# A change to a kernel

A Trainium2 kernel in raw Bass. Each change is traced through the code before it is run; then its result is given, and at the end why.

## The inputs

From the reference program:

~~~python
kernel_name = 'mk_dlrm_tower_d1_rec_r8_3c3762'
~~~

The reference program's inputs, by name, type and shape:

~~~text
r_dense_features: float32 [2048, 128]
ids: int32 [2048, 26]
tbl_0: float32 [125000, 128]
tbl_1: float32 [1250, 128]
tbl_2: float32 [1250, 128]
tbl_3: float32 [1250, 128]
tbl_4: float32 [1250, 128]
tbl_5: float32 [12500, 128]
tbl_6: float32 [1000, 128]
tbl_7: float32 [12500, 128]
tbl_8: float32 [1000, 128]
tbl_9: float32 [1250, 128]
tbl_10: float32 [1000, 128]
tbl_11: float32 [1000, 128]
tbl_12: float32 [12500, 128]
tbl_13: float32 [1250, 128]
tbl_14: float32 [12500, 128]
tbl_15: float32 [12500, 128]
tbl_16: float32 [12500, 128]
tbl_17: float32 [1000, 128]
tbl_18: float32 [1250, 128]
tbl_19: float32 [1000, 128]
tbl_20: float32 [12500, 128]
tbl_21: float32 [1000, 128]
tbl_22: float32 [12500, 128]
tbl_23: float32 [1250, 128]
tbl_24: float32 [1250, 128]
tbl_25: float32 [1000, 128]
W_top1: float32 [607, 512]
b_top1: float32 [512]
W_top2: float32 [512, 256]
b_top2: float32 [256]
W_top3: float32 [256, 1]
~~~

## The kernel

This version passes the check below.

~~~python
from contextlib import ExitStack
import concourse.bass as bass
from concourse import mybir
BATCH, TABLES, D = 2048, 26, 128
HALF, TILE, SPG = 256, 128, 4
JT = TILE // SPG
GPH = HALF // SPG
NHALF = BATCH // HALF
SLOTS = TABLES + 1
COLS = TABLES
ROWS = 32
PAIRS = TABLES * (TABLES + 1) // 2
FCH = 3
FK = PAIRS // FCH
H1, H2 = 512, 256
M1, M2 = H1 // 128, H2 // 128
HOT_ROWS = 1000
HOT_CH = 8
HOT_K = HOT_ROWS // HOT_CH
HOT = [6, 8, 10, 11, 17, 19, 21]
GATHERED = [t for t in range(TABLES) if t not in HOT]
ORDER = GATHERED + HOT
NG, NH = len(GATHERED), len(HOT)
TGROUPS = [list(range(a, min(a + 4, NG))) for a in range(0, NG, 4)]
GR = len(TGROUPS)
GB = JT // 4
UNITS = 2
HB = (NH + 1) // 2
RAW = 3
BACK, PAIR, LAYER1, LAYER2, LAYER3, USES = 0, 7, 9, 11, 12, 13
DRAINS = "vavavav" "vv" "aa" "a" "v"
def drained_before(i):
    return DRAINS[:i].count("v"), DRAINS[:i].count("a")
def width(c):
    return TABLES - c
def first_pair(c):
    return sum(width(i) for i in range(c))
def build(nc, ids_tiles, ids_hot, dense_t, tables, w1_dense, w1_pairs, b1, w2, b2, w3, y):
    fp32, f32r, i32 = mybir.dt.float32, mybir.dt.float32r, mybir.dt.int32
    ALU, ACT = mybir.AluOpType, mybir.ActivationFunctionType
    ctx = ExitStack()
    with ctx:
        def sb(name, shape, dt=fp32):
            return ctx.enter_context(nc.sbuf_tensor(name, shape, dt))
        def sem(name):
            return ctx.enter_context(nc.semaphore(name))
        ids_sb = sb("ids_sb", [128, 2 * NHALF + 2, TABLES], i32)
        index = sb("index", [128, 2, TABLES], i32)
        ids_cast = sb("ids_cast", [128, NH * HALF], i32)
        dense = sb("dense", [D, HALF])
        dense_hi, dense_lo = sb("dense_hi", [D, HALF], f32r), sb("dense_lo", [D, HALF], f32r)
        emb = sb("emb", [128, 2, NG * D])
        embT = sb("embT", [D, 2, JT, SPG, ROWS])
        onehot = sb("onehot", [128, UNITS, HOT_CH, HALF], f32r)
        hot_hi = sb("hot_hi", [HOT_K, NH, HOT_CH * D], f32r)
        hot_lo = sb("hot_lo", [HOT_K, NH, HOT_CH * D], f32r)
        row_id = sb("row_id", [128, HOT_CH])
        row_id_i = sb("row_id_i", [128, HOT_CH], i32)
        dots = sb("dots", [128, COLS, GPH])
        pairs_all = sb("pairs", [128, SPG, PAIRS])
        pairs = pairs_all[0:GPH, :, :]
        pairs_hi, pairs_lo = sb("pairs_hi", [FK, FCH, HALF], f32r), sb("pairs_lo", [FK, FCH, HALF], f32r)
        w1d_hi, w1d_lo = sb("w1d_hi", [128, H1], f32r), sb("w1d_lo", [128, H1], f32r)
        w1p_hi, w1p_lo = sb("w1p_hi", [FK, FCH * H1], f32r), sb("w1p_lo", [FK, FCH * H1], f32r)
        w2_hi, w2_lo = sb("w2_hi", [128, M1 * H2], f32r), sb("w2_lo", [128, M1 * H2], f32r)
        w3s = sb("w3s", [128, M2])
        b1s = sb("b1s", [128, M1])
        b2s = sb("b2s", [128, M2])
        h1 = sb("h1", [128, M1 * HALF])
        h1_hi, h1_lo = sb("h1_hi", [128, M1 * HALF], f32r), sb("h1_lo", [128, M1 * HALF], f32r)
        h2 = sb("h2", [128, M2, HALF])
        ys = sb("ys", [128, NHALF * 2])
        ident = sb("ident", [128, 128])
        scrap = sb("scrap", [1, 4])
        raw = [dots[:, :, :].rearrange("p c g -> p (c g)"), pairs_all[:, :, :].rearrange("p s f -> p (s f)"), h1]
        def bank(name):
            return ctx.enter_context(nc.psum_tensor(name, [128, 512], fp32))
        turn_ps = [bank(f"turn_ps{i}") for i in range(2)]
        hot_ps = [bank(f"hot_ps{i}") for i in range(2)]
        dots_ps = [bank(f"dots_ps{i}") for i in range(2)]
        misc_ps = [bank(f"misc_ps{i}") for i in range(2)]
        s_ids, s_out = sem("s_ids"), sem("s_out")
        s_consts = sem("s_consts")
        s_dense = sem("s_dense")
        s_cast = [sem(f"s_cast{i}") for i in range(2)]
        s_raw = [sem(f"s_raw{i}") for i in range(RAW)]
        s_fold = sem("s_fold")
        s_ident, s_rowid, s_rowid_f = sem("s_ident"), sem("s_rowid"), sem("s_rowid_f")
        split_hi, split_lo = sem("split_hi"), sem("split_lo")
        index_ready = [sem(f"index_ready{t}") for t in range(2)]
        gathered = [sem(f"gathered{t}") for t in range(2)]
        turn_full = sem("turn_full")
        turned = sem("turned")
        dense_in = sem("dense_in")
        dense_split_hi, dense_split = sem("dense_split_hi"), sem("dense_split")
        onehot_ready, hot_done = sem("onehot_ready"), sem("hot_done")
        hot_in = sem("hot_in")
        dots_full = sem("dots_full")
        dots_v, dots_a = sem("dots_v"), sem("dots_a")
        misc_full = sem("misc_full")
        misc_v, misc_a = sem("misc_v"), sem("misc_a")
        pairs_hi_ready = sem("pairs_hi_ready")
        h1_hi_ready, h1_ready = sem("h1_hi_ready"), sem("h1_ready")
        block = ctx.enter_context(nc.Block())
        def rows(slot, first, count):
            return embT[:, slot, :, :, first:first + count]
        def dots_part(t, b, s):
            at = t * JT + 4 * b
            return dots[32 * s:32 * s + 32, :, at:at + 4]
        def dots_bank(b, s):
            v = dots_ps[b % 2][32 * s:32 * s + 32, :].rearrange("p (g c) -> p c g", g=4)
            return v[:, s * 32:s * 32 + COLS, :]
        jobs = [(n % RAW, HOT_K, HOT_CH * D, hot_hi[:, n, :], hot_lo[:, n, :]) for n in range(NH)]
        jobs.append((2, 128, M1 * H2, w2_hi[:, :], w2_lo[:, :]))
        jobs.append((1, FK, 2 * H1, w1p_hi[:, 0:2 * H1], w1p_lo[:, 0:2 * H1]))
        jobs.append((2, FK, H1, w1p_hi[:, 2 * H1:3 * H1], w1p_lo[:, 2 * H1:3 * H1]))
        jobs.append((1, 128, H1, w1d_hi[:, :], w1d_lo[:, :]))
        NJ, FOLD = len(jobs), len(jobs) - 1
        def staged(eng, j):
            slot, parts, size = jobs[j][:3]
            eng.wait_ge(s_raw[slot], 16 * sum(job[0] == slot for job in jobs[:j + 1]))
            if j == FOLD:
                eng.wait_ge(s_fold, 1)
            return raw[slot][0:parts, 0:size]
        @block.sync
        def _(sp):
            def load_cast(part, half):
                a, b = (0, UNITS * HALF) if part == 0 else (UNITS * HALF, NH * HALF)
                src = ids_hot[bass.ds(half, 1), a:b]
                sp.dma_start(ids_cast[:, a:b], bass.AP(src.tensor, src.offset, [[0, 128], [1, b - a]]))\
                  .then_inc(s_cast[part], 16)
            def load_dense(half):
                sp.dma_start(dense[:, :], dense_t[bass.ds(half, 1), :, :].rearrange("a d n -> d (a n)"))\
                  .then_inc(s_dense, 16)
            sources = [tables[t].rearrange("(p c) d -> p (c d)", c=HOT_CH) for t in HOT]
            sources.append(w2.rearrange("(a p) n -> p a n", p=128))
            sources.append(w1_pairs[0:2 * FK, :].rearrange("(a p) n -> p a n", a=2))
            sources.append(w1_pairs[2 * FK:3 * FK, :])
            sources.append(w1_dense.rearrange("(a p) n -> p a n", a=2))
            def load_job(j):
                slot, parts, size = jobs[j][:3]
                before = [i for i in range(j) if jobs[i][0] == slot]
                if before:
                    sp.wait_ge(split_lo, before[-1] + 1)
                if j == NH:
                    sp.wait_ge(split_lo, NH)
                if j == FOLD:
                    size = 2 * H1
                out = raw[slot][0:parts, 0:size]
                if len(sources[j].shape) == 3:
                    out = out.rearrange("p (a n) -> p a n", a=sources[j].shape[1])
                sp.dma_start(out, sources[j]).then_inc(s_raw[slot], 16)
            sp.dma_start(ids_sb[:, 0:2 * NHALF, :], ids_tiles).then_inc(s_ids, 16)
            load_cast(0, 0)
            load_job(0)
            load_job(1)
            load_cast(1, 0)
            load_job(2)
            load_dense(0)
            sp.dma_start(w3s[:, :], w3).then_inc(s_consts, 16)
            sp.dma_start(b1s[:, :], b1).then_inc(s_consts, 16)
            sp.dma_start(b2s[:, :], b2).then_inc(s_consts, 16)
            for j in range(3, NH):
                load_job(j)
                if j == 3:
                    sp.wait_ge(onehot_ready, UNITS)
                    load_cast(0, 1)
            for j in range(NH, NJ):
                load_job(j)
            with sp.Fori(0, NHALF) as k:
                sp.wait_ge(onehot_ready, NH * (k + 1))
                load_cast(1, k + 1)
                sp.wait_ge(dense_split, k + 1)
                load_dense(k + 1)
                sp.wait_ge(onehot_ready, NH * (k + 1) + UNITS)
                load_cast(0, k + 2)
            sp.wait_ge(misc_v, DRAINS.count("v") * NHALF + 1)
            sp.dma_start(y, ys[:, :]).then_inc(s_out, 16)
            sp.wait_ge(s_out, 16)
            sp.wait_ge(s_cast[0], 16 * (NHALF + 2))
            sp.wait_ge(s_cast[1], 16 * (NHALF + 1))
            sp.wait_ge(s_dense, 16 * (NHALF + 1))
        @block.gpsimd
        def _(pool):
            pool.iota(row_id_i[:, :], [[1, HOT_CH]], base=0, channel_multiplier=HOT_CH).then_inc(s_rowid, 1)
            pool.memset(ident[:, :], 0.0).then_inc(s_ident, 1)
            pool.wait_ge(s_ident, 1)
            pool.affine_select(out=ident[:, :], in_=ident[:, :], compare_op=ALU.not_equal, fill=1.0,
                               base=0, pattern=[[-1, 128]], channel_multiplier=1).then_inc(s_ident, 1)
            with pool.Fori(0, NHALF) as k:
                for t in range(2):
                    pool.wait_ge(index_ready[t], k + 1)
                    pool.nop(nofuse=True)
                    for n, table in enumerate(GATHERED):
                        pool.indirect_dma_start(
                            emb[:, t, n * D:(n + 1) * D], None, tables[table],
                            bass.IndirectOffsetOnAxis(index[:, t, table:table + 1], 0)).then_inc(gathered[t], 16)
        @block.tensor
        def _(pe):
            def hot(k, n, first):
                b = n // 2
                if n % 2 == 0:
                    pe.wait_ge(hot_in, HB * k + b + 1)
                if first:
                    pe.wait_ge(split_lo, n + 1)
                pe.wait_ge(onehot_ready, NH * k + n + 1)
                out = hot_ps[b % 2][:, (n % 2) * HALF:(n % 2 + 1) * HALF]
                for c in range(HOT_CH):
                    for part in (hot_hi, hot_lo):
                        mm = nc.tensor.matmul(out, part[:, n, c * D:(c + 1) * D],
                                              onehot[0:HOT_K, n % UNITS, c, :],
                                              start=(c == 0 and part is hot_hi),
                                              stop=(c == HOT_CH - 1 and part is hot_lo))
                mm.then_inc(hot_done, 1)
            def turn(k, t, first, last):
                if first == 0:
                    pe.wait_ge(gathered[t], 16 * NG * (k + 1))
                for g, group in list(enumerate(TGROUPS))[first:last]:
                    u = t * GR + g
                    pe.wait_ge(turned, 2 * GR * k + u + 1)
                    for m, n in enumerate(group):
                        mm = nc.tensor.transpose(turn_ps[u % 2][:, m * 128:(m + 1) * 128],
                                                 emb[:, t, n * D:(n + 1) * D], ident[:, :])
                    mm.then_inc(turn_full, 1)
            def gram(k, t):
                pe.wait_ge(turned, 2 * GR * k + GR * (t + 1) + 2)
                pe.wait_ge(dense_in, k + 1)
                pe.wait_ge(hot_in, HB * (k + 1) + 2)
                for b in range(GB):
                    u = t * GB + b
                    pe.wait_ge(dots_v, 2 * GB * k + u + 1)
                    pe.wait_ge(dots_a, 2 * GB * k + u + 1)
                    for m in range(4):
                        group = embT[:, t, 4 * b + m, :, :]
                        out = dots_ps[b % 2][:, m * 128:(m + 1) * 128].rearrange("p (s c) -> p s c", s=SPG)
                        mm = nc.tensor.matmul(out[:, :, 0:COLS], group.rearrange("d s r -> d (s r)"),
                                              group[:, :, 0:COLS], start=True, stop=True)
                    mm.then_inc(dots_full, 1)
            def misc_bank(q, i):
                before = USES - 1 if i == 0 else USES - 2 if i == 1 else i - 2
                done = drained_before(before + 1)
                at = 1 if DRAINS[before] == "a" else 0
                n = DRAINS.count(DRAINS[before])
                pe.wait_ge((misc_v, misc_a)[at], n * q + (1 if i < 2 else done[at] + 1))
                return misc_ps[i % 2]
            def misc_drained(q, i):
                done = drained_before(i)
                pe.wait_ge(misc_v, DRAINS.count("v") * q + done[0] + 1)
                pe.wait_ge(misc_a, DRAINS.count("a") * q + done[1] + 1)
            def back(q, i):
                if i == 0:
                    pe.wait_ge(dots_v, 2 * GB * (q + 1) + 2)
                    pe.wait_ge(dots_a, 2 * GB * (q + 1) + 2)
                ps = misc_bank(q, BACK + i)
                pe.nop(nofuse=True)
                for m, c in enumerate(range(4 * i, min(4 * i + 4, COLS))):
                    mm = nc.tensor.transpose(ps[0:GPH, m * 128:(m + 1) * 128], dots[:, c, :], ident[:, :])
                mm.then_inc(misc_full, 1)
            def pair(q, i):
                if i == 0:
                    misc_drained(q, PAIR)
                ps = misc_bank(q, PAIR + i)
                pe.nop(nofuse=True)
                for f in range(2 * i, min(2 * i + 2, FCH)):
                    for s in range(SPG):
                        at = f % 2 * HALF + s * GPH
                        mm = nc.tensor.transpose(ps[0:FK, at:at + GPH], pairs[:, s, f * FK:(f + 1) * FK],
                                                 ident[0:GPH, 0:GPH])
                mm.then_inc(misc_full, 1)
            def split_product(out, chunks):
                terms = [term for w_hi, w_lo, x_hi, x_lo in chunks for term in ((w_hi, x_hi), (w_hi, x_lo), (w_lo, x_hi))]
                for n, (w, x) in enumerate(terms):
                    mm = nc.tensor.matmul(out, w, x, start=(n == 0), stop=(n == len(terms) - 1))
                return mm
            def layer1(q, i):
                if i == 0:
                    misc_drained(q, LAYER1)
                    pe.wait_ge(split_lo, NJ)
                    pe.wait_ge(dense_split, q + 1)
                ps = misc_bank(q, LAYER1 + i)
                for m in (2 * i, 2 * i + 1):
                    cols = slice(m * 128, (m + 1) * 128)
                    chunks = [(w1d_hi[:, cols], w1d_lo[:, cols], dense_hi[:, :], dense_lo[:, :])]
                    for f in range(FCH):
                        cols = slice(f * H1 + m * 128, f * H1 + (m + 1) * 128)
                        chunks.append((w1p_hi[:, cols], w1p_lo[:, cols], pairs_hi[:, f, :], pairs_lo[:, f, :]))
                    mm = split_product(ps[:, m % 2 * HALF:(m % 2 + 1) * HALF], chunks)
                mm.then_inc(misc_full, 1)
            def layer2(q, m):
                if m == 0:
                    pe.wait_ge(h1_ready, 2 * (q + 1))
                    misc_bank(q, LAYER2)
                ps = misc_ps[LAYER2 % 2]
                chunks = []
                for c in range(M1):
                    cols, x = slice(c * H2 + m * 128, c * H2 + (m + 1) * 128), slice(c * HALF, (c + 1) * HALF)
                    chunks.append((w2_hi[:, cols], w2_lo[:, cols], h1_hi[:, x], h1_lo[:, x]))
                mm = split_product(ps[:, m * HALF:(m + 1) * HALF], chunks)
                if m == M2 - 1:
                    mm.then_inc(misc_full, 1)
            def layer3(q):
                misc_drained(q, LAYER3)
                ps = misc_bank(q, LAYER3)
                for a in range(2):
                    for c in range(M2):
                        mm = nc.tensor.matmul(ps[:, a:a + 1], h2[:, c, a * 128:(a + 1) * 128], w3s[:, c:c + 1],
                                              start=(c == 0), stop=(c == M2 - 1))
                mm.then_inc(misc_full, 1)
            def half(k, first):
                q = None if first else k - 1
                for n in range(4):
                    hot(k, n, first)
                    if not first:
                        for i in range(2 * n, min(2 * n + 2, PAIR)):
                            back(q, i)
                turn(k, 0, 0, 2)
                hot(k, 4, first)
                turn(k, 0, 2, 4)
                if not first:
                    pair(q, 0)
                hot(k, 5, first)
                turn(k, 0, 4, GR)
                if not first:
                    pair(q, 1)
                if NH > 6:
                    hot(k, 6, first)
                if not first:
                    layer1(q, 0)
                if NH > 7:
                    hot(k, 7, first)
                if not first:
                    layer1(q, 1)
                gram(k, 0)
                turn(k, 1, 0, 2)
                if not first:
                    layer2(q, 0)
                turn(k, 1, 2, GR)
                if not first:
                    layer2(q, 1)
                gram(k, 1)
                if not first:
                    layer3(q)
            pe.wait_ge(s_ident, 2)
            half(0, True)
            pe.wait_ge(s_consts, 48)
            with pe.Fori(1, NHALF) as k:
                half(k, False)
            q = NHALF - 1
            for i in range(PAIR):
                back(q, i)
            for i in range(2):
                pair(q, i)
            for i in range(2):
                layer1(q, i)
            for m in range(M2):
                layer2(q, m)
            layer3(q)
        def misc_wait(eng, q, i):
            eng.wait_ge(misc_full, USES * q + i + 1)
        def back_out(eng, copy, q, i):
            misc_wait(eng, q, i)
            for m, c in enumerate(range(4 * i, min(4 * i + 4, COLS))):
                v = misc_ps[i % 2][0:GPH, m * 128:(m + 1) * 128].rearrange("g (s r) -> g s r", s=SPG)
                at = first_pair(c)
                last = copy(pairs[:, :, at:at + width(c)], v[:, :, c + 1:c + 1 + width(c)])
            last.then_inc(misc_v if DRAINS[i] == "v" else misc_a, 1)
        def pair_bank(i):
            w = (min(2 * i + 2, FCH) - 2 * i) * HALF
            return slice(2 * i * HALF, 2 * i * HALF + w), misc_ps[(PAIR + i) % 2][0:FK, 0:w]
        @block.scalar
        def _(act):
            def copy(out, in_):
                return nc.scalar.activation(out, in_, ACT.Copy)
            def split(j):
                data = staged(act, j)
                copy(jobs[j][3], data).then_inc(split_hi, 1)
            def hot_out(k, b):
                w = min(2, NH - 2 * b)
                act.wait_ge(hot_done, NH * k + 2 * b + w)
                for t in range(2):
                    v = hot_ps[b % 2][:, 0:w * HALF].rearrange("d (f t j s) -> d t j s f", f=w, t=2, j=JT)
                    out = copy(rows(t, 1 + NG + 2 * b, w), v[:, t])
                out.then_inc(hot_in, 1)
            def turn_out(k, t, first, last):
                for g, group in list(enumerate(TGROUPS))[first:last]:
                    u = t * GR + g
                    act.wait_ge(turn_full, 2 * GR * k + u + 1)
                    w = len(group)
                    v = turn_ps[u % 2][:, 0:w * 128].rearrange("d (f s j) -> d j s f", f=w, s=SPG)
                    copy(rows(t, 1 + group[0], w), v).then_inc(turned, 1)
            def dots_out(k, t, between={}):
                for b in range(GB):
                    if b in between:
                        between[b]()
                    act.wait_ge(dots_full, 2 * GB * k + t * GB + b + 1)
                    for s in (2, 3):
                        out = copy(dots_part(t, b, s), dots_bank(b, s))
                    out.then_inc(dots_a, 1)
            def pair_hi(q, i):
                misc_wait(act, q, PAIR + i)
                at, ps = pair_bank(i)
                copy(pairs_hi[:, :, :].rearrange("p f n -> p (f n)")[:, at], ps).then_inc(pairs_hi_ready, 1)
            def layer1_out(q, i):
                misc_wait(act, q, LAYER1 + i)
                for m in (2 * i, 2 * i + 1):
                    out = nc.scalar.activation(h1[:, m * HALF:(m + 1) * HALF],
                                               misc_ps[(LAYER1 + i) % 2][:, m % 2 * HALF:(m % 2 + 1) * HALF],
                                               ACT.Relu, bias=b1s[:, m:m + 1])
                out.then_inc(misc_a, 1)
            def layer1_hi(q, i):
                act.wait_ge(misc_a, DRAINS.count("a") * q + drained_before(LAYER1 + i + 1)[1] + 1)
                part = slice(2 * i * HALF, (2 * i + 2) * HALF)
                copy(h1_hi[:, part], h1[:, part]).then_inc(h1_hi_ready, 1)
            def layer2_out(q):
                misc_wait(act, q, LAYER2)
                for m in range(M2):
                    out = nc.scalar.activation(h2[:, m, :], misc_ps[LAYER2 % 2][:, m * HALF:(m + 1) * HALF],
                                               ACT.Relu, bias=b2s[:, m:m + 1])
                out.then_inc(misc_a, 1)
            def dense_hi_out(k):
                act.wait_ge(s_dense, 16 * (k + 1))
                copy(dense_hi[:, :], dense[:, :]).then_inc(dense_split_hi, 1)
            def half(k, first):
                q = None if first else k - 1
                for n in range(4):
                    if n % 2:
                        hot_out(k, n // 2)
                    if not first and 2 * n + 1 < PAIR:
                        back_out(act, copy, q, 2 * n + 1)
                turn_out(k, 0, 0, 4)
                if not first:
                    pair_hi(q, 0)
                turn_out(k, 0, 4, GR)
                hot_out(k, 2)
                if not first:
                    pair_hi(q, 1)
                if NH == 7:
                    hot_out(k, 3)
                if not first:
                    layer1_out(q, 0)
                    layer1_hi(q, 0)
                if NH == 8:
                    hot_out(k, 3)
                if not first:
                    layer1_out(q, 1)
                if first:
                    act.wait_ge(split_lo, NH)
                dots_out(k, 0, {1: lambda: first or layer1_hi(q, 1), 2: lambda: dense_hi_out(k)})
                if first:
                    for j in range(NH, NJ):
                        split(j)
                turn_out(k, 1, 0, GR)
                if not first:
                    layer2_out(q)
                dots_out(k, 1)
            for j in range(NH):
                split(j)
            act.wait_ge(s_consts, 48)
            half(0, True)
            with act.Fori(1, NHALF) as k:
                half(k, False)
            q = NHALF - 1
            for i in range(1, PAIR, 2):
                back_out(act, copy, q, i)
            for i in range(2):
                pair_hi(q, i)
            for i in range(2):
                layer1_out(q, i)
                layer1_hi(q, i)
            layer2_out(q)
        @block.vector
        def _(dve):
            def copy(out, in_):
                return nc.vector.tensor_copy(out, in_)
            def rest(out, full, high):
                return nc.vector.tensor_tensor(out, full, high, ALU.subtract)
            def split(j):
                data = staged(dve, j)
                dve.wait_ge(split_hi, j + 1)
                rest(jobs[j][4], data, jobs[j][3]).then_inc(split_lo, 1)
            def stage(t, tile):
                copy(index[:, t, :], ids_sb[:, bass.ds(tile, 1), :].rearrange("p a f -> p (a f)"))\
                    .then_inc(index_ready[t], 1)
            def stage_next(k, t):
                dve.wait_ge(turn_full, 2 * GR * k + GR * (t + 1))
                stage(t, 2 * k + t + 2)
            def one_hot(n, chunks=range(HOT_CH)):
                ids = ids_cast[0:HOT_K, n * HALF:(n + 1) * HALF]
                for c in chunks:
                    out = nc.vector.tensor_scalar(onehot[0:HOT_K, n % UNITS, c, :], ids, row_id[0:HOT_K, c:c + 1], None,
                                                  ALU.is_equal)
                if c == HOT_CH - 1:
                    out.then_inc(onehot_ready, 1)
            def one_hot_again(k, n):
                dve.wait_ge(hot_done, NH * k + n - UNITS + 1)
                one_hot(n)
            def dense_rows(k):
                dve.wait_ge(s_dense, 16 * (k + 1))
                for t in range(2):
                    v = dense[:, :].rearrange("d (s t j) -> d t j s", s=SPG, t=2)
                    out = copy(rows(t, 0, 1).rearrange("d j s r -> d j (s r)"), v[:, t])
                out.then_inc(dense_in, 1)
            def dots_out(k, t, ahead=False, between=None):
                for b in range(GB):
                    if between and b == 2:
                        between()
                    dve.wait_ge(dots_full, 2 * GB * k + t * GB + b + 1)
                    for s in (0, 1):
                        out = copy(dots_part(t, b, s), dots_bank(b, s))
                    out.then_inc(dots_v, 1)
                    if ahead:
                        if b == 0:
                            dve.wait_ge(hot_done, NH * (k + 1))
                        step = UNITS * HOT_CH // GB
                        one_hot(b * step // HOT_CH, range(b * step % HOT_CH, b * step % HOT_CH + step))
            def pair_lo(q, i):
                dve.wait_ge(pairs_hi_ready, 2 * q + i + 1)
                at, ps = pair_bank(i)
                rest(pairs_lo[:, :, :].rearrange("p f n -> p (f n)")[:, at], ps,
                     pairs_hi[:, :, :].rearrange("p f n -> p (f n)")[:, at]).then_inc(misc_v, 1)
            def h1_lo_out(q, i):
                dve.wait_ge(h1_hi_ready, 2 * q + i + 1)
                part = slice(2 * i * HALF, (2 * i + 2) * HALF)
                rest(h1_lo[:, part], h1[:, part], h1_hi[:, part]).then_inc(h1_ready, 1)
            def result(q):
                misc_wait(dve, q, LAYER3)
                copy(ys[:, bass.ds(2 * q, 2)], misc_ps[LAYER3 % 2][:, 0:2]).then_inc(misc_v, 1)
            def half(k, first):
                q = None if first else k - 1
                dense_rows(k)
                for n in range(2, 6):
                    if first:
                        split(n)
                    else:
                        back_out(dve, copy, q, 2 * n - 4)
                    one_hot_again(k, n)
                for n in (6, 7):
                    if first and n < NH:
                        split(n)
                    if n == 6 and n < NH:
                        one_hot_again(k, n)
                    if not first:
                        pair_lo(q, n - 6)
                    if n == 6:
                        stage_next(k, 0)
                    elif n < NH:
                        one_hot_again(k, n)
                if not first:
                    h1_lo_out(q, 0)
                dve.wait_ge(s_cast[0], 16 * (k + 2))
                def low_parts():
                    if not first:
                        h1_lo_out(q, 1)
                    dve.wait_ge(dense_split_hi, k + 1)
                    rest(dense_lo[:, :], dense[:, :], dense_hi[:, :]).then_inc(dense_split, 1)
                dots_out(k, 0, between=low_parts)
                if first:
                    for j in range(NH, NJ):
                        if j == FOLD:
                            dve.wait_ge(s_raw[jobs[j][0]], 16 * sum(job[0] == jobs[j][0] for job in jobs))
                            v = raw[jobs[j][0]]
                            nc.vector.tensor_tensor(v[:, 0:H1], v[:, 0:H1], v[:, H1:2 * H1], ALU.add).then_inc(s_fold, 1)
                        split(j)
                stage_next(k, 1)
                dots_out(k, 1, ahead=True)
                if not first:
                    result(q)
            nc.vector.memset(rows(0, SLOTS, ROWS - SLOTS), 0.0).then_inc(turned, 2)
            nc.vector.memset(rows(1, SLOTS, ROWS - SLOTS), 0.0).then_inc(hot_in, 2)
            nc.vector.memset(ids_sb[:, 2 * NHALF:, :], 0).then_inc(dots_v, 2)
            nc.vector.memset(scrap[:, 0:1], 0.0).then_inc(dots_a, 2)
            nc.vector.memset(scrap[:, 1:2], 0.0).then_inc(misc_v, 1)
            nc.vector.memset(scrap[:, 2:3], 0.0).then_inc(misc_a, 1)
            dve.wait_ge(s_ids, 16)
            for t in range(2):
                stage(t, t)
            dve.wait_ge(s_rowid, 1)
            copy(row_id[:, :], row_id_i[:, :]).then_inc(s_rowid_f, 1)
            dve.wait_ge(s_rowid_f, 1)
            dve.wait_ge(s_cast[0], 16)
            for n in range(UNITS):
                one_hot(n)
                split(n)
            dve.wait_ge(s_cast[1], 16)
            half(0, True)
            with dve.Fori(1, NHALF) as k:
                dve.wait_ge(s_cast[1], 16 * (k + 1))
                half(k, False)
            q = NHALF - 1
            for i in range(0, PAIR, 2):
                back_out(dve, copy, q, i)
            for i in range(2):
                pair_lo(q, i)
            for i in range(2):
                h1_lo_out(q, i)
            result(q)
def kernel(**inputs):
    import numpy as _np
    import concourse.bacc as _bacc
    from concourse import mybir as _mybir
    from concourse.bass_utils import run_bass_kernel_spmd as _run
    a = {name: _np.asarray(v) for name, v in inputs.items()}
    perm = []
    for c in range(COLS):
        for r in range(c + 1, SLOTS):
            if c == 0:
                perm.append(D + ORDER[r - 1])
            else:
                f, g = sorted((ORDER[c - 1], ORDER[r - 1]))
                perm.append(D + TABLES + f * (TABLES - 1) - f * (f - 1) // 2 + g - f - 1)
    w1 = a["W_top1"]
    ids = a["ids"].reshape(NHALF // 2, SPG, 2, 2, JT, TABLES)
    ids_tiles = ids.transpose(1, 4, 0, 2, 3, 5).reshape(TILE, 2 * NHALF, TABLES)
    ids_hot = ids[..., HOT].transpose(0, 2, 5, 3, 4, 1).reshape(NHALF, NH * HALF)
    dense = a["r_dense_features"].reshape(NHALF // 2, SPG, 2, GPH, D).transpose(0, 2, 4, 1, 3).reshape(NHALF, D, HALF)
    arrays = {
        "ids_tiles": ids_tiles,
        "ids_hot": _np.concatenate([ids_hot, ids_hot[:2]]),
        "dense_t": _np.concatenate([dense, dense[:1]]),
        "w1_dense": _np.concatenate([w1[:D], w1[-D:]]),
        "w1_pairs": w1[perm],
        "b1": a["b_top1"].reshape(-1, 128).T,
        "w2": a["W_top2"],
        "b2": a["b_top2"].reshape(-1, 128).T,
        "w3": a["W_top3"].reshape(-1, 128).T,
    }
    arrays.update({f"tbl_{t}": a[f"tbl_{t}"] for t in range(TABLES)})
    nc = _bacc.Bacc("TRN2", target_bir_lowering=False, num_devices=1)
    h = {}
    for name in arrays:
        arrays[name] = _np.ascontiguousarray(arrays[name])
        h[name] = nc.dram_tensor(name, arrays[name].shape, _mybir.dt.from_np(arrays[name].dtype), kind="ExternalInput").ap()
    y = nc.dram_tensor("y", (128, NHALF * 2), _mybir.dt.float32, kind="ExternalOutput").ap()
    build(nc, h["ids_tiles"], h["ids_hot"], h["dense_t"], [h[f"tbl_{t}"] for t in range(TABLES)], h["w1_dense"],
          h["w1_pairs"], h["b1"], h["w2"], h["b2"], h["w3"], y)
    r = _run(nc, [arrays], core_ids=[0])
    out = r.results[0]["y"].reshape(2, GPH, NHALF // 2, 2, 2)
    return _np.ascontiguousarray(out.transpose(2, 4, 0, 3, 1)).reshape(BATCH, 1)
~~~

## The check

Each version is built for the chip and then run in the instruction-level simulator with its race detector on. The run must end, and the outputs must be finite and agree with the reference within bounds. A version can fail by a data race, a semaphore race, a deadlock, NaN or inf, wrong values, a read of memory that it has not written, or a refusal by the build. The simulator fills memory that was never written with NaN and refuses most reads of bytes that still belong to an earlier tile.

## Change 1, to the kernel above

~~~diff
--- before.py
+++ after.py
@@ -10,8 +10,12 @@
 COLS = TABLES
 ROWS = 32
 PAIRS = TABLES * (TABLES + 1) // 2
+CPAIRS = COLS // 2
+MERGED = sum(TABLES - 1 - c for c in range(0, COLS, 2))
+REST = MERGED - 128
+POS = 128 + 64
 FCH = 3
-FK = PAIRS // FCH
+FK = [128, 128, 64 + REST]
 H1, H2 = 512, 256
 M1, M2 = H1 // 128, H2 // 128
 HOT_ROWS = 1000
@@ -27,14 +31,14 @@
 UNITS = 2
 HB = (NH + 1) // 2
 RAW = 3
-BACK, PAIR, LAYER1, LAYER2, LAYER3, USES = 0, 7, 9, 11, 12, 13
-DRAINS = "vavavav" "vv" "aa" "a" "v"
+BACK, PAIR, LAYER1, LAYER2, LAYER3, USES = 0, 4, 6, 8, 9, 10
+DRAINS = "vava" "vv" "aa" "a" "v"
 def drained_before(i):
     return DRAINS[:i].count("v"), DRAINS[:i].count("a")
-def width(c):
-    return TABLES - c
-def first_pair(c):
-    return sum(width(i) for i in range(c))
+def width(cp):
+    return TABLES - 1 - 2 * cp
+def first_merged(cp):
+    return sum(width(i) for i in range(cp))
 def build(nc, ids_tiles, ids_hot, dense_t, tables, w1_dense, w1_pairs, b1, w2, b2, w3, y):
     fp32, f32r, i32 = mybir.dt.float32, mybir.dt.float32r, mybir.dt.int32
     ALU, ACT = mybir.AluOpType, mybir.ActivationFunctionType
@@ -57,11 +61,11 @@
         row_id = sb("row_id", [128, HOT_CH])
         row_id_i = sb("row_id_i", [128, HOT_CH], i32)
         dots = sb("dots", [128, COLS, GPH])
-        pairs_all = sb("pairs", [128, SPG, PAIRS])
-        pairs = pairs_all[0:GPH, :, :]
-        pairs_hi, pairs_lo = sb("pairs_hi", [FK, FCH, HALF], f32r), sb("pairs_lo", [FK, FCH, HALF], f32r)
+        pairs_all = sb("pairs_all", [128, HOT_CH * D])
+        pairs = pairs_all[:, 0:SPG * POS].rearrange("p (s f) -> p s f", s=SPG)
+        pairs_hi, pairs_lo = sb("pairs_hi", [128, FCH, HALF], f32r), sb("pairs_lo", [128, FCH, HALF], f32r)
         w1d_hi, w1d_lo = sb("w1d_hi", [128, H1], f32r), sb("w1d_lo", [128, H1], f32r)
-        w1p_hi, w1p_lo = sb("w1p_hi", [FK, FCH * H1], f32r), sb("w1p_lo", [FK, FCH * H1], f32r)
+        w1p_hi, w1p_lo = sb("w1p_hi", [128, FCH * H1], f32r), sb("w1p_lo", [128, FCH * H1], f32r)
         w2_hi, w2_lo = sb("w2_hi", [128, M1 * H2], f32r), sb("w2_lo", [128, M1 * H2], f32r)
         w3s = sb("w3s", [128, M2])
         b1s = sb("b1s", [128, M1])
@@ -72,7 +76,7 @@
         ys = sb("ys", [128, NHALF * 2])
         ident = sb("ident", [128, 128])
         scrap = sb("scrap", [1, 4])
-        raw = [dots[:, :, :].rearrange("p c g -> p (c g)"), pairs_all[:, :, :].rearrange("p s f -> p (s f)"), h1]
+        raw = [dots[:, :, :].rearrange("p c g -> p (c g)"), pairs_all, h1]
         def bank(name):
             return ctx.enter_context(nc.psum_tensor(name, [128, 512], fp32))
         turn_ps = [bank(f"turn_ps{i}") for i in range(2)]
@@ -112,8 +116,8 @@
             return v[:, s * 32:s * 32 + COLS, :]
         jobs = [(n % RAW, HOT_K, HOT_CH * D, hot_hi[:, n, :], hot_lo[:, n, :]) for n in range(NH)]
         jobs.append((2, 128, M1 * H2, w2_hi[:, :], w2_lo[:, :]))
-        jobs.append((1, FK, 2 * H1, w1p_hi[:, 0:2 * H1], w1p_lo[:, 0:2 * H1]))
-        jobs.append((2, FK, H1, w1p_hi[:, 2 * H1:3 * H1], w1p_lo[:, 2 * H1:3 * H1]))
+        jobs.append((1, 128, 2 * H1, w1p_hi[:, 0:2 * H1], w1p_lo[:, 0:2 * H1]))
+        jobs.append((2, FK[2], H1, w1p_hi[0:FK[2], 2 * H1:3 * H1], w1p_lo[0:FK[2], 2 * H1:3 * H1]))
         jobs.append((1, 128, H1, w1d_hi[:, :], w1d_lo[:, :]))
         NJ, FOLD = len(jobs), len(jobs) - 1
         def staged(eng, j):
@@ -134,8 +138,8 @@
                   .then_inc(s_dense, 16)
             sources = [tables[t].rearrange("(p c) d -> p (c d)", c=HOT_CH) for t in HOT]
             sources.append(w2.rearrange("(a p) n -> p a n", p=128))
-            sources.append(w1_pairs[0:2 * FK, :].rearrange("(a p) n -> p a n", a=2))
-            sources.append(w1_pairs[2 * FK:3 * FK, :])
+            sources.append(w1_pairs[0:256, :].rearrange("(a p) n -> p a n", a=2))
+            sources.append(w1_pairs[256:, :])
             sources.append(w1_dense.rearrange("(a p) n -> p a n", a=2))
             def load_job(j):
                 slot, parts, size = jobs[j][:3]
@@ -237,7 +241,7 @@
                                               group[:, :, 0:COLS], start=True, stop=True)
                     mm.then_inc(dots_full, 1)
             def misc_bank(q, i):
-                before = USES - 1 if i == 0 else USES - 2 if i == 1 else i - 2
+                before = (i - 2) % USES
                 done = drained_before(before + 1)
                 at = 1 if DRAINS[before] == "a" else 0
                 n = DRAINS.count(DRAINS[before])
@@ -253,19 +257,22 @@
                     pe.wait_ge(dots_a, 2 * GB * (q + 1) + 2)
                 ps = misc_bank(q, BACK + i)
                 pe.nop(nofuse=True)
-                for m, c in enumerate(range(4 * i, min(4 * i + 4, COLS))):
-                    mm = nc.tensor.transpose(ps[0:GPH, m * 128:(m + 1) * 128], dots[:, c, :], ident[:, :])
+                for m, cp in enumerate(range(4 * i, min(4 * i + 4, CPAIRS))):
+                    mm = nc.tensor.transpose(ps[:, m * 128:(m + 1) * 128],
+                                             dots[:, 2 * cp:2 * cp + 2, :].rearrange("p c g -> p (c g)"), ident[:, :])
                 mm.then_inc(misc_full, 1)
             def pair(q, i):
                 if i == 0:
                     misc_drained(q, PAIR)
                 ps = misc_bank(q, PAIR + i)
                 pe.nop(nofuse=True)
-                for f in range(2 * i, min(2 * i + 2, FCH)):
-                    for s in range(SPG):
-                        at = f % 2 * HALF + s * GPH
-                        mm = nc.tensor.transpose(ps[0:FK, at:at + GPH], pairs[:, s, f * FK:(f + 1) * FK],
-                                                 ident[0:GPH, 0:GPH])
+                for s in range(SPG):
+                    if i == 0:
+                        mm = nc.tensor.transpose(ps[:, s * 128:(s + 1) * 128], pairs[:, s, 0:128], ident[:, :])
+                    else:
+                        at = slice(s * GPH, (s + 1) * GPH)
+                        nc.tensor.transpose(ps[0:FK[2], at], pairs[64:128, s, 64:MERGED], ident[64:128, 64:128])
+                        mm = nc.tensor.transpose(ps[0:64, at], pairs[0:64, s, 128:POS], ident[0:64, 0:64])
                 mm.then_inc(misc_full, 1)
             def split_product(out, chunks):
                 terms = [term for w_hi, w_lo, x_hi, x_lo in chunks for term in ((w_hi, x_hi), (w_hi, x_lo), (w_lo, x_hi))]
@@ -283,7 +290,8 @@
                     chunks = [(w1d_hi[:, cols], w1d_lo[:, cols], dense_hi[:, :], dense_lo[:, :])]
                     for f in range(FCH):
                         cols = slice(f * H1 + m * 128, f * H1 + (m + 1) * 128)
-                        chunks.append((w1p_hi[:, cols], w1p_lo[:, cols], pairs_hi[:, f, :], pairs_lo[:, f, :]))
+                        chunks.append((w1p_hi[0:FK[f], cols], w1p_lo[0:FK[f], cols],
+                                       pairs_hi[0:FK[f], f, :], pairs_lo[0:FK[f], f, :]))
                     mm = split_product(ps[:, m % 2 * HALF:(m % 2 + 1) * HALF], chunks)
                 mm.then_inc(misc_full, 1)
             def layer2(q, m):
@@ -311,8 +319,7 @@
                 for n in range(4):
                     hot(k, n, first)
                     if not first:
-                        for i in range(2 * n, min(2 * n + 2, PAIR)):
-                            back(q, i)
+                        back(q, n)
                 turn(k, 0, 0, 2)
                 hot(k, 4, first)
                 turn(k, 0, 2, 4)
@@ -359,14 +366,22 @@
             eng.wait_ge(misc_full, USES * q + i + 1)
         def back_out(eng, copy, q, i):
             misc_wait(eng, q, i)
-            for m, c in enumerate(range(4 * i, min(4 * i + 4, COLS))):
-                v = misc_ps[i % 2][0:GPH, m * 128:(m + 1) * 128].rearrange("g (s r) -> g s r", s=SPG)
-                at = first_pair(c)
-                last = copy(pairs[:, :, at:at + width(c)], v[:, :, c + 1:c + 1 + width(c)])
-            last.then_inc(misc_v if DRAINS[i] == "v" else misc_a, 1)
+            ps = misc_ps[i % 2]
+            cps = range(4 * i, min(4 * i + 4, CPAIRS))
+            for m, cp in enumerate(cps):
+                v = ps[:, m * 128:(m + 1) * 128].rearrange("g (s r) -> g s r", s=SPG)
+                at = first_merged(cp)
+                copy(pairs[:, :, at:at + width(cp)], v[:, :, 2 * cp + 2:2 * cp + 2 + width(cp)])
+            v = ps[0:GPH, 8 * i + 1:8 * i + 2]
+            at = MERGED + 4 * i
+            v = bass.AP(v.tensor, v.offset, [v.ap[0], [ROWS, SPG], [128 + 2, len(cps)]])
+            copy(pairs[0:GPH, :, at:at + len(cps)], v).then_inc(misc_v if DRAINS[i] == "v" else misc_a, 1)
         def pair_bank(i):
-            w = (min(2 * i + 2, FCH) - 2 * i) * HALF
-            return slice(2 * i * HALF, 2 * i * HALF + w), misc_ps[(PAIR + i) % 2][0:FK, 0:w]
+            ps = misc_ps[(PAIR + i) % 2]
+            if i == 0:
+                return (ps[:, :].rearrange("p (s f g) -> p f s g", s=SPG, f=2),
+                        *(x[:, 0:2, :].rearrange("p f (s g) -> p f s g", s=SPG) for x in (pairs_hi, pairs_lo)))
+            return ps[0:FK[2], 0:HALF], pairs_hi[0:FK[2], 2, :], pairs_lo[0:FK[2], 2, :]
         @block.scalar
         def _(act):
             def copy(out, in_):
@@ -398,8 +413,8 @@
                     out.then_inc(dots_a, 1)
             def pair_hi(q, i):
                 misc_wait(act, q, PAIR + i)
-                at, ps = pair_bank(i)
-                copy(pairs_hi[:, :, :].rearrange("p f n -> p (f n)")[:, at], ps).then_inc(pairs_hi_ready, 1)
+                ps, high, low = pair_bank(i)
+                copy(high, ps).then_inc(pairs_hi_ready, 1)
             def layer1_out(q, i):
                 misc_wait(act, q, LAYER1 + i)
                 for m in (2 * i, 2 * i + 1):
@@ -425,8 +440,8 @@
                 for n in range(4):
                     if n % 2:
                         hot_out(k, n // 2)
-                    if not first and 2 * n + 1 < PAIR:
-                        back_out(act, copy, q, 2 * n + 1)
+                    if not first and n % 2:
+                        back_out(act, copy, q, n)
                 turn_out(k, 0, 0, 4)
                 if not first:
                     pair_hi(q, 0)
@@ -515,9 +530,8 @@
                         one_hot(b * step // HOT_CH, range(b * step % HOT_CH, b * step % HOT_CH + step))
             def pair_lo(q, i):
                 dve.wait_ge(pairs_hi_ready, 2 * q + i + 1)
-                at, ps = pair_bank(i)
-                rest(pairs_lo[:, :, :].rearrange("p f n -> p (f n)")[:, at], ps,
-                     pairs_hi[:, :, :].rearrange("p f n -> p (f n)")[:, at]).then_inc(misc_v, 1)
+                ps, high, low = pair_bank(i)
+                rest(low, ps, high).then_inc(misc_v, 1)
             def h1_lo_out(q, i):
                 dve.wait_ge(h1_hi_ready, 2 * q + i + 1)
                 part = slice(2 * i * HALF, (2 * i + 2) * HALF)
@@ -531,8 +545,8 @@
                 for n in range(2, 6):
                     if first:
                         split(n)
-                    else:
-                        back_out(dve, copy, q, 2 * n - 4)
+                    elif n in (2, 4):
+                        back_out(dve, copy, q, n - 2)
                     one_hot_again(k, n)
                 for n in (6, 7):
                     if first and n < NH:
@@ -561,6 +575,7 @@
                             v = raw[jobs[j][0]]
                             nc.vector.tensor_tensor(v[:, 0:H1], v[:, 0:H1], v[:, H1:2 * H1], ALU.add).then_inc(s_fold, 1)
                         split(j)
+                    nc.vector.memset(pairs[0:GPH, :, MERGED + CPAIRS:POS], 0.0)
                 stage_next(k, 1)
                 dots_out(k, 1, ahead=True)
                 if not first:
@@ -600,15 +615,20 @@
     from concourse import mybir as _mybir
     from concourse.bass_utils import run_bass_kernel_spmd as _run
     a = {name: _np.asarray(v) for name, v in inputs.items()}
-    perm = []
-    for c in range(COLS):
-        for r in range(c + 1, SLOTS):
+    w1 = a["W_top1"]
+    def weight_rows(found):
+        rows = []
+        for c, r in found:
             if c == 0:
-                perm.append(D + ORDER[r - 1])
+                rows.append(D + ORDER[r - 1])
             else:
                 f, g = sorted((ORDER[c - 1], ORDER[r - 1]))
-                perm.append(D + TABLES + f * (TABLES - 1) - f * (f - 1) // 2 + g - f - 1)
-    w1 = a["W_top1"]
+                rows.append(D + TABLES + f * (TABLES - 1) - f * (f - 1) // 2 + g - f - 1)
+        return w1[rows]
+    even, odd = ([(c + side, r) for c in range(0, COLS, 2) for r in range(c + 2, SLOTS)] for side in (0, 1))
+    even += [(c, c + 1) for c in range(0, COLS, 2)]
+    w1_pairs = [weight_rows(even[:128]), weight_rows(odd[:128]), weight_rows(even[128:]),
+                _np.zeros((POS - len(even), H1), w1.dtype), weight_rows(odd[128:])]
     ids = a["ids"].reshape(NHALF // 2, SPG, 2, 2, JT, TABLES)
     ids_tiles = ids.transpose(1, 4, 0, 2, 3, 5).reshape(TILE, 2 * NHALF, TABLES)
     ids_hot = ids[..., HOT].transpose(0, 2, 5, 3, 4, 1).reshape(NHALF, NH * HALF)
@@ -618,7 +638,7 @@
         "ids_hot": _np.concatenate([ids_hot, ids_hot[:2]]),
         "dense_t": _np.concatenate([dense, dense[:1]]),
         "w1_dense": _np.concatenate([w1[:D], w1[-D:]]),
-        "w1_pairs": w1[perm],
+        "w1_pairs": _np.concatenate(w1_pairs),
         "b1": a["b_top1"].reshape(-1, 128).T,
         "w2": a["W_top2"],
         "b2": a["b_top2"].reshape(-1, 128).T,
~~~

### Trace

1. The hunks in order.
- Constants: CPAIRS=13, MERGED=25+23+...+1=169, REST=41, POS=192, FK=[128,128,105]. USES falls from 13 to 10, and DRAINS becomes "vava"+"vv"+"aa"+"a"+"v". `first_merged` replaces `first_pair`.
- Buffers: `pairs_all` becomes [128,1024], with `pairs` a view of its first 768 columns. `pairs_hi/lo` and `w1p_hi/lo` get 128 partitions, and raw[1] is `pairs_all`.
- Jobs and sources: w1_pairs rows 0:256 and 256:.
- PE: `misc_bank`, `back`, `pair`, `layer1`, and the schedule of `half`.
- Drains: `back_out`, `pair_bank`, `pair_hi`, `pair_lo`, and the ACT and DVE schedules.
- One DVE memset of pairs columns 182:192.
- Host: order of the weight rows.

2. Host order. `even` has 169+13=182 entries and `odd` has 169. The rows are 128+128+54+10+41=361. `w1_pairs[256:, :]` has 105 rows, equal to FK[2]. Job 8 takes 2x128 rows into 1024 columns, and raw[1] has exactly 1024. Hot jobs (1024) and FOLD (2*512) also fit. `pairs_all` shrinks from 5616 to 4096 bytes per partition, so space closes.

3. `back`. `dots[:, 2*cp:2*cp+2, :]` is [128,128], so the output has partitions c*64+g and columns s*32+r. Trips i=0,1,2 carry four column pairs and i=3 carries one (cp=12). Each bank holds at most 512 fp32 values.

4. `back_out`. For cp=0, columns r=2..26 (25 wide) go to positions 0..24. For cp=6, r=14..26 (13 wide). For cp=12, r=26 goes to position 168. Partitions 0:64 hold (c,r) and 64:128 hold (c+1,r), with r from c+2. That is the order of `even` and `odd`. The remaining pair (c,c+1) sits at m*128+s*32+8i+2m+1. The hand-built pattern has base 8i+1 and steps 32 and 130, which matches. Its largest offset, at i=2, is 17+96+390=503, inside 512. Destinations are 169+4i+m, up to 181, agreeing with the tail of `even`. The partition step comes from `v.ap[0]` in dim 0, as required, so the AP is legal.

5. Who writes pairs columns 182:192? `nc.vector.memset(pairs[0:GPH, :, MERGED + CPAIRS:POS], 0.0)` runs once after the splits. No later copy reaches past 181, so the zeros persist. It overlaps staging bytes: FOLD occupies raw[1]. ACT's FOLD read is done, because DVE's `split` waits `split_hi >= j+1`. The DMA is covered by s_raw, and the fold's write by s_fold. DVE's own last read precedes the memset in its FIFO, and the Trainium skill says the next op does not start until the pipe empties, with the warning limited to read-after-write. This is write-after-read.
Is PE's read ordered after the memset? `misc_drained(0, PAIR)` needs misc_v >= 3, reached only by DVE's `back_out` 0 and 2. Those wait on misc_full, which follows PE's wait on `dots_v` 2*GB+2, reached by DVE ops issued well after the memset. Several DVE ops and cross-engine round trips lie between. Closes.

6. Could ACT's `back_out` of q=0 overwrite raw[1] while a split reads it? Its misc_full comes from `back(0,1)`, after `back(0,0)` waited for dots_v 2*GB+2. The last of those increments follow every DVE split, each of which followed the ACT split. Closes.

7. Semaphore counts. The drains are v at 0,2,4,5,9 and a at 1,3,6,7,8, five each. `before = (i - 2) % USES`: i=0 gives 8 (layer 2, bank 0, a), waiting misc_a >= 5q+1. i=1 gives 9 (layer 3, bank 1, v), waiting misc_v >= 5q+1. At q=0 the initial memsets supply 1. Use 2 waits misc_v 5q+2, use 3 misc_a 5q+2, use 4 misc_v 5q+3. Use 8 waits misc_a 5q+4 (drain of use 6), and use 9 misc_a 5q+5 (use 7). Bank parity holds because USES is even. At the end SP waits misc_v >= 5*8+1=41, and the total is 41.

8. Deadlock by schedule? PE runs hot0, back0, hot1, back1, hot2, back2, hot3, back3. DVE runs back_out 0, one-hot 2 (hot_done 7k+1), one-hot 3 (7k+2), back_out 2, one-hot 4 (7k+3), one-hot 5 (7k+4). hot2 needs one-hot 2, and back2 needs back_out 0; both are ahead. ACT runs hot_out 0 (7k+2), back_out 1, hot_out 1 (7k+4), back_out 3. back3 needs back_out 1, which needs only back1. hot4 needs one-hot 4, after back_out 2, whose back2 is earlier on PE. No cycle. The tail drains 0,2 on DVE and 1,3 on ACT.

9. `pair` i=0. Each [128,128] transpose puts positions on partitions and (f,g) in columns s*128+f*64+g. `pair_bank` views this as p f s g, against pairs_hi columns f*256+s*64+g. Both sides are [128,2,4,64], three free dims, which fits the three 3-D patterns of `tensor_tensor`. Only one input is PSUM. The column order s*64+g is that of `dense`.

10. `pair` i=1. The first transpose reads pairs[64:128, s, 64:169], giving 105 rows by 64. Rows 64..104 are odd positions 128..168, and rows 0..63 are junk. The second writes rows 0..63 from even positions 128..191. The final rows agree with the weight rows. All source columns are written. The identities share the operands' start partitions 64 and 0.

11. Is that pair of writes safe on PE? The row groups differ: operands at 64:128 against 0:64, while both write partitions 0..63 of the same bank. The Trainium skill says that row tiles must not write a bank at once, and that collisions were measured for row tiles of one tiling mode with one bank and quadrant. Here the first output spans 105 partitions and the second 64, so the array tiles are 64x128 and 64x64, not plainly one mode. The skill does not say what happens between modes. It does say that matmuls start and complete in program order, so the overwrite lands last. The values are right; the hazard stays open as a possible bank conflict.

12. `layer1` reads only 0:FK[f] rows of weights and pairs, all written: job 9 fills 105 rows, and pair_hi/pair_lo fill 105. The waits on misc_v 5q+5 and `split_lo` NJ cover them. The overwrite of `pairs` in the next trip follows misc_full of later PE work, and dots rewrites follow dots_full likewise. Closes.

13. Weighing. Indices, counts, ordering and shapes close. The riskiest access is `nc.tensor.transpose(ps[0:64, at], pairs[0:64, s, 128:POS], ident[0:64, 0:64])`, overwriting rows just written from another row group. It is closed for values by matmul program order, and only partly for a bank conflict. A pass is the likelier forecast, with a bank conflict as the main alternative.

Verdict before the run: it passes the check (chance of passing: 63 in 100).

### Result

The version failed with a data race.

~~~text
RaceCondition: Single-core race (core 0)
WRITE(pairs_all) without proper synchronization with prior op READ(pairs_all) which is DVE instruction #97, but this WRITE is only synchronized with DVE instructions through #96.
Prior Instruction I-1679 : DVE TensorTensor wait:S[split_hi]>=11 out=[dt.float32r@w1d_lo_set:[[512, 128], [1, 512]]] in=[dt.float32@pairs_all_set:[[1024, 128], [1, 512]], dt.float32r@w1d_hi_set:[[512, 128], [1, 512]]] op=AluOpType.subtract  update:S[split_lo]++1
Current Instruction I-1680 : DVE Memset out=[dt.float32@pairs_all_set+182:[[1024, 64], [192, 4], [1, 10]]] mode=Const constant=0 
~~~

## Trying a fix

The message pairs two DVE instructions. Prior I-1679, DVE instruction #97, is the FOLD split's subtract: it reads `pairs_all` columns 0 to 511 and raises `split_lo`. Current I-1680 is the added memset at `+182`, step 192, four runs of 10, so it writes columns 182:192 and 374:384 of that read. It is synchronized only through #96, the fold, by `s_fold`. Step 5 took FIFO order as enough for this write-after-read; the check wants the reader's completion. The line at fault is the memset placed directly after the splits. A repair must order it after #97. `split(j)` already increments `split_lo` once per job, so a DVE wait for NJ = 11 counts #97's increment and needs no new semaphore. The fold's in-place write needs nothing: SP's reload already waited for the earlier split.

~~~diff
--- before.py
+++ after.py
@@ -576,4 +576,5 @@
                             nc.vector.tensor_tensor(v[:, 0:H1], v[:, 0:H1], v[:, H1:2 * H1], ALU.add).then_inc(s_fold, 1)
                         split(j)
+                    dve.wait_ge(split_lo, NJ)
                     nc.vector.memset(pairs[0:GPH, :, MERGED + CPAIRS:POS], 0.0)
                 stage_next(k, 1)
~~~

All eleven increments of `split_lo` precede the wait on DVE, so it cannot deadlock, and it makes the subtract's read complete before the memset writes. ACT's read of `pairs_all` is covered by `split_hi`. PE's later read follows the memset through DVE's increments of `misc_v`. Counts and space stay as they were. The main remaining risk is the overlapping pair of transposes in `pair` with i = 1, from different row groups into one bank, which this run did not reach. Chance of passing: 82 in 100.

The patched version failed with a data race.

~~~text
PsumBankConflict: PSUM bank conflict (core 0): PE WRITE(misc_ps1) and the earlier PE WRITE(misc_ps1) both use PSUM bank 7, partitions 0-31, and nothing orders them: the earlier instruction is PE instruction #347 and engine PE is only synchronized with PE instructions through #319. PSUM collision: two Tensor Engine matmuls from different row tiles (stationary operands at SBUF partitions 64 and 0, tiling mode 64x128) write the same PSUM bank quadrant (partitions 0-104 and 0-63) without ordering. The PE array runs different row tiles of one tiling mode concurrently; on trn2 this is NRT error 1004 (PSUM_COLLISION) at 4 or more fp32 columns per matmul and silently wrong sums at 1-2 columns. Order the two with a semaphore wait, or put them on different banks. (neuron-cc's scheduler fences such pairs, in a pass concourse does not run; Tile serializes the accesses to each PSUM bank.)
[cut]
~~~

### A second try, on top of the first

The first race is gone; a fault it hid now shows, the one step 11 left open. The earlier write is PE instruction #347, while PE is synchronized only through #319. The stationary operands start at SBUF partitions 64 and 0. In `pair` with i = 1 the two transposes of each s write partitions 0-104 and 0-63 of `misc_ps1`, bank 7, with no wait between. The next s repeats the clash in reverse, since even disjoint columns share the bank. A repair has to keep the row tiles apart throughout. All four transposes from partitions 64:128 can go first, the last raising a new semaphore; PE waits for q + 1, then issues the four from 0:64, which overwrite the junk rows. One wait per half thus replaces seven crossings. No other printed PE access starts at partition 64.

~~~diff
--- before.py
+++ after.py
@@ -103,4 +103,5 @@
         dots_v, dots_a = sem("dots_v"), sem("dots_a")
         misc_full = sem("misc_full")
+        odd_turned = sem("odd_turned")
         misc_v, misc_a = sem("misc_v"), sem("misc_a")
         pairs_hi_ready = sem("pairs_hi_ready")
@@ -267,10 +268,15 @@
                 ps = misc_bank(q, PAIR + i)
                 pe.nop(nofuse=True)
-                for s in range(SPG):
-                    if i == 0:
+                if i == 0:
+                    for s in range(SPG):
                         mm = nc.tensor.transpose(ps[:, s * 128:(s + 1) * 128], pairs[:, s, 0:128], ident[:, :])
-                    else:
+                else:
+                    for s in range(SPG):
                         at = slice(s * GPH, (s + 1) * GPH)
-                        nc.tensor.transpose(ps[0:FK[2], at], pairs[64:128, s, 64:MERGED], ident[64:128, 64:128])
+                        mm = nc.tensor.transpose(ps[0:FK[2], at], pairs[64:128, s, 64:MERGED], ident[64:128, 64:128])
+                    mm.then_inc(odd_turned, 1)
+                    pe.wait_ge(odd_turned, q + 1)
+                    for s in range(SPG):
+                        at = slice(s * GPH, (s + 1) * GPH)
                         mm = nc.tensor.transpose(ps[0:64, at], pairs[0:64, s, 128:POS], ident[0:64, 0:64])
                 mm.then_inc(misc_full, 1)
~~~

Every crossing between row tiles now has a completed wait between its two sides, and the four writes on each side share one row tile. The semaphore rises once per half, to 8, and the wait asks for q + 1 after that half's own increment, so it cannot deadlock. The overwrite still lands last and `misc_full` still comes once. Later users of bank 7 wait for drains. What remains is a value or race fault beyond the point that the runs reached. Chance of passing: 85 in 100.

The patched version passed the check.

The run confirms both orderings in the simulator; the patched version was not run on a chip. The patch cures both faults and keeps the merged transposes. It gives up any overlap of the two row tiles on PE, and adds a semaphore and one PE wait per half. The run tested both tries' hunks together; the first run with only the DVE wait had already shown the first race gone.

## Why change 1 failed

The rule for the memset comes from the first message: for the checker, DVE program order does not order a write after an earlier read there; it takes a wait that covers the reader's completion, directly or through something ordered after it, or an explicit drain between the two. Before the change no DVE write to `pairs_all` followed the FOLD split directly. The first stores there after it were the `back_out` copies, behind a chain through `dots_v` and `misc_full`.

The second fault has its own rule, stated by the second message and by the Trainium skill's PSUM page: writes from different row tiles of one tiling mode may not share a bank and quadrant without ordering, and PE queue order does not supply it. Before the change every transpose in `pair` read `pairs` from partition 0, so only one row tile wrote there.

On a chip. Harm from the memset is unclear: the skill's VectorE page measures stale data only for read-after-write, and says both that the next op waits for an empty pipe and that an op not held starts earlier. By its model this memset is not held. For row tiles the PSUM page reports error 1004 at 4 or more columns per matmul; these transposes write 64.

The trace in hindsight. Step 5 had the right pair and closed it wrongly: "The Trainium skill says the next op does not start until the pipe empties, with the warning limited to read-after-write." The same page calls that gap "not a data-visibility fence" and says a next op that is not held starts earlier. Step 5 took a warning about read-after-write as proof that write-after-read is safe. The kernel waits even on DVE after its own fold, with `eng.wait_ge(s_fold, 1)`; the new memset had no such wait.

Step 5's other conclusion, that PE's read follows the memset, held. It rests on `dots_v` and `misc_v` increments from DVE instructions queued after the memset, not on the "several DVE ops" in between. The patched version keeps that chain, with a memset that still has no increment of its own.

Step 11 found the second fault's pair and both start partitions, then argued that the tiles were "not plainly one mode"; the second message reports one mode, 64x128. Its "The values are right" leaned on program order, which does not keep concurrent row tiles apart. Step 13 rightly named that transpose as risky, yet counted ordering among the things that close and forecast a pass. An open hazard that the check tests for should have pulled the chance down.

To carry over. When a change adds a VectorE write to a buffer that an earlier VectorE instruction reads, intersect the byte ranges and look for an explicit drain between the two or a wait that covers that reader's completion, directly or through a chain. VectorE queue order and the automatic DRAIN after each VectorE op do not satisfy this checker. When PE operands lie in different row tiles of one tiling mode, look likewise for a wait between their writes to one quadrant of one PSUM bank.
